# A change to a kernel

A Trainium2 kernel in raw Bass. Each change is traced through the code before it is run; then its result is given, and at the end why.

## The inputs

From the reference program:

~~~python
kernel_name = 'mk_xattn_seq_d1_seqx_r4_10e815'
~~~

The reference program's inputs, by name, type and shape:

~~~text
x: float32 [32, 256, 256]
ctx_1024: float32 [32, 256, 256]
mask_BxSxS2_bk1: bool [32, 256, 256]
L0_xattn_wq: float32 [256, 256]
L0_xattn_wk: float32 [256, 256]
L0_xattn_wv: float32 [256, 256]
L0_xattn_wo: float32 [256, 256]
L0_xattn_gamma: float32 [256]
L0_xattn_beta: float32 [256]
~~~

## The kernel

This version passes the check below. Parts that the changes do not touch are left out, as marked.

~~~python
import concourse.bass as bass
from concourse import mybir
from contextlib import ExitStack
F32 = mybir.dt.float32
F32R = mybir.dt.float32r
BF16 = mybir.dt.bfloat16
U8 = mybir.dt.uint8
U16 = mybir.dt.uint16
I32 = mybir.dt.int32
ACT = mybir.ActivationFunctionType
ALU = mybir.AluOpType
AX = mybir.AxisListType
# ... lines 13 to 19 stand in the diff
        self.t, self.c = t, c
        self.n = c if isinstance(t, int) and t == 0 else t * UNROLL + c
        self.ring = c % UNROLL
        self.side = c % 2
        self.round = c // UNROLL if isinstance(t, int) else t + c // UNROLL
        self.turn = c // 2 if isinstance(t, int) else t * (UNROLL // 2) + c // 2
    def __add__(self, n):
        return Batch(self.t, self.c + n)
    def __sub__(self, n):
        return Batch(self.t, self.c - n)
    def from_(self, n):
        return self.c >= n
    def exists(self, batches):
        return not isinstance(self.t, int) or self.c < batches
def build(nc, x, ctx_in, mask, wq, wk, wv, wo, gamma, beta, out):
    B, S, D = x.shape
    SK = ctx_in.shape[1]
    H, HD = 16, 16
    SCALE = float(HD) ** -0.5
    QT = S // P
    DT = D // P
    BK = 64
    ALL = SK // BK
    HG = P // HD
    NG = H // HG
# ... lines 45 to 51 stand in the diff
            return ctx.enter_context(nc.sbuf_tensor(name, shape, dt))
        def pb(name, shape, dt=F32):
            return ctx.enter_context(nc.psum_tensor(name, shape, dt))
        def sem(name):
            return ctx.enter_context(nc.semaphore(name))
# ... lines 57 to 64 stand in the diff
        wq_in = sb("wq_in", [P, DT, D])
        wk_in = sb("wk_in", [P, DT, D])
        wv_sb = sb("wv_sb", [P, DT, D])
        wo_sb = sb("wo_sb", [P, DT, D])
# ... lines 69 to 90 stand in the diff
        attn_raw = sb("attn_raw", [P, NG * S])
        attn = sb("attn", [P, NG * S])
        z = [sb(f"z{n}", [P, QT, D]) for n in range(2)]
# ... lines 94 to 98 left out
        shift = [sb(f"shift{n}", [P, QT]) for n in range(2)]
# ... lines 100 to 106 left out
        sc = pb("sc", [P, NP * S])
        p_x = pb("p_x", [P, 512])
# ... lines 109 to 115 stand in the diff
        s_affine = sem("s_affine")
        s_mask_in = [sem(f"s_mask_in{n}") for n in range(LOOKS)]
# ... lines 118 to 120 left out
        s_x_loaded = [sem(f"s_x_loaded{n}") for n in range(UNROLL)]
        class Way:
            def __init__(self, name, blocks):
                def sem_(what):
# ... lines 125 to 130 stand in the diff
                self.c_turned = sem_("c_turned")
                self.m_turned = sem_("m_turned")
                self.x_copied = sem_("x_copied")
                self.c_copied = sem_("c_copied")
                self.m_copied = sem_("m_copied")
                self.k_proj = sem_("k_proj")
                self.q_proj = sem_("q_proj")
                self.v_proj = sem_("v_proj")
                self.k_rounded = sem_("k_rounded")
                self.k_copied = sem_("k_copied")
                self.k_hi_spread = sem_("k_hi_spread")
# ... lines 142 to 156 stand in the diff
                self.pv_copied = sem_("pv_copied")
                self.recip = sem_("recip")
                self.attn = sem_("attn")
                self.out_mm = sem_("out_mm")
# ... lines 161 to 166 left out
                self.shift = sem_("shift")
                self.zn = sem_("zn")
# ... lines 169 to 174 stand in the diff
            for i in range(UNROLL):
                slot(Batch(0, i))
            with eng.Fori(0, B // UNROLL - 2) as t:
# ... lines 178 to 181 left out
        def take_way(eng, program):
# ... lines 183 to 185 left out
                program(last_block)
            with eng.Else():
# ... lines 188 to 196 stand in the diff
            for to, d in ((wq_in, wq), (wk_in, wk), (wv_sb, wv), (wo_sb, wo)):
                sp.dma_start(to[:, :, :], d.rearrange("(t p) n -> p t n", p=P)).then_inc(s_weights, 16)
            for i in range(UNROLL):
# ... lines 200 to 207 stand in the diff
                                 y[b.side][:, :, :]).then_inc(w.stored[b.side], 16)
                def slot(i):
                    if i.from_(UNROLL):
                        sp.wait_ge(w.z, i.n - (UNROLL - 1))
                        load_x(i)
                    load_ctx(i)
                    if i.from_(UNROLL):
                        store(i - UNROLL)
                slots(sp, slot)
                for b in range(B - UNROLL, B):
                    store(Batch(0, b))
                for n in range(2):
                    sp.wait_ge(w.stored[n], 16 * (B // 2))
            take_way(sp, program)
        @block.gpsimd
        def _(pool):
            made = [0]
            def step(ins):
                made[0] += 1
                ins.then_inc(s_const, 1)
                pool.wait_ge(s_const, made[0])
            step(pool.memset(ident[:, :], 0.0))
            step(pool.affine_select(out=ident[:, :], in_=ident[:, :], compare_op=ALU.not_equal, fill=1.0, base=0,
                                    pattern=[[-1, P]], channel_multiplier=1))
            step(pool.memset(head_rows[:, :], 1.0))
            step(pool.affine_select(out=head_rows[:, :], in_=head_rows[:, :], compare_op=ALU.is_ge, fill=0.0, base=0,
# ... lines 234 to 268 stand in the diff
                    if b.from_(2):
                        pool.wait_ge(w.zn, b.n - 1)
                    pool.tensor_tensor(rstd[m][:, :], var_eps[m][:, :], half_neg[:, :], ALU.pow).then_inc(w.rstd, 1)
                    pool.wait_ge(w.rstd, b.n + 1)
                    pool.tensor_tensor(mu_rstd[m][:, :], moments[m][:, :, 0], rstd[m][:, :],
# ... lines 274 to 279 stand in the diff
                    pool.tensor_tensor(zg[:, :, :], zn[m][:, :, :],
                                       gamma_sb[:, :].unsqueeze(1).to_broadcast([P, QT, D]),
                                       ALU.mult).then_inc(w.zg, 1)
                    pool.wait_ge(w.zg, b.n + 1)
                    if b.from_(2):
                        pool.wait_ge(w.stored[m], b.turn * 16)
# ... lines 286 to 342 stand in the diff
                        act.wait_ge(w.attn, b.n)
                    act.activation(sums[:, :], p_x[:, :], ACT.Copy).then_inc(w.sums_copied, 1)
                    act.wait_ge(w.pv, (b.n + 1) * KB)
                    act.activation(attn_raw[:, :], p_k[:, :], ACT.Copy).then_inc(w.pv_copied, 1)
                def normalise(b):
                    m = b.side
                    act.wait_ge(w.shift, b.n + 1)
                    if b.from_(2):
                        act.wait_ge(w.zg, b.n - 1)
                    for t in range(QT):
                        last = act.activation(zn[m][:, t, :], z[m][:, t, :], ACT.Identity, bias=shift[m][:, t:t + 1],
                                              scale=rstd[m][:, t:t + 1])
                    last.then_inc(w.zn, 1)
# ... lines 356 to 381 stand in the diff
                dve.tensor_reduce(least[:, n:n + 1], m_in[:, r, 0:SK - BK].bitcast(U16), AX.XY,
                                  ALU.min).then_inc(s_look, 1)
            dve.wait_ge(s_look, LOOKS)
            dve.tensor_reduce(least_row[:, :], least[:, :], AX.X, ALU.min).then_inc(s_look, 1)
            dve.wait_ge(s_look_turned, 1)
            dve.tensor_reduce(least_all[:, :], p_q[0:1, 0:P], AX.X, ALU.min).then_inc(s_look, 1)
# ... lines 388 to 420 stand in the diff
                        dve.tensor_reduce(row_max[:, kb, :], sc[:, :].rearrange("p (r c) -> p r c", c=BK), AX.X,
                                          ALU.max).then_inc(w.max_red, 1)
                    dve.wait_ge(w.max_red, (b.n + 1) * KB)
                    if KB > 1:
# ... lines 425 to 450 stand in the diff
                        last = dve.bn_stats(stats[:, t, :], z[b.side][:, t, :])
                    last.then_inc(w.stats, 1)
# ... lines 453 to 456 left out
                def variance(b):
                    m = b.side
                    for t in range(QT):
                        last = dve.bn_aggr(moments[m][:, t, :], stats[:, t, :])
                    last.then_inc(w.moments, 1)
# ... lines 462 to 492 stand in the diff
                    variance(b)
            take_way(dve, program)
        @block.tensor
        def _(pe):
            pe.wait_ge(s_const, N_CONST)
            pe.wait_ge(s_const_r, 1)
            pe.wait_ge(s_look, LOOKS + 1)
# ... lines 500 to 575 stand in the diff
                    if (b + 1).exists(B):
                        pe.wait_ge(w.x_copied, b.n + 2)
# ... lines 578 to 632 stand in the diff
                                             wo_sb[:, g, :], start=(g == 0), stop=(g == NG - 1))
                    last.then_inc(w.out_mm, 1)
# ... lines 635 to 641 left out
                def slot(i):
                    more = (i + 1).exists(B)
                    if more:
# ... lines 645 to 657 stand in the diff
                        scores(i, kb)
                        weigh(i, kb)
                    if more:
# ... lines 661 to 683 left out
~~~

## The check

Each version is built for the chip and then run in the instruction-level simulator with its race detector on. The run must end, and the outputs must be finite and agree with the reference within bounds. A version can fail by a data race, a semaphore race, a deadlock, NaN or inf, wrong values, a read of memory that it has not written, or a refusal by the build. The simulator fills memory that was never written with NaN and refuses most reads of bytes that still belong to an earlier tile. The race detector takes semaphore waits and drains, with what follows from them, as order. Queue order serves between TensorE's matmuls and transposes, except in the row-tile case below; on another engine it does not order a compute instruction's write after an earlier compute instruction's read, whatever the distance. It also counts as data races, when nothing orders them, two engines on one PSUM bank and 32-partition quadrant, reads included; two matmuls from different row tiles of one tiling mode into one bank and quadrant; and two Pool instructions in which different Q7 cores both read or both write the same 16 partitions, the cores being counted from each operand's start partition. A wait on an engine's compute instruction covers its earlier compute instructions. Most reads of SBUF or PSUM bytes last written under another tensor's name are refused, padding included.

## Change 1, to the kernel above

~~~diff
--- before.py
+++ after.py
@@ -13,7 +13,7 @@
 P = 128
 BIG = 2.0 ** 100
 EPS = 1e-5
-N_CONST = 17
+N_CONST = 15
 UNROLL = 4
 class Batch:
     def __init__(self, t, c):
@@ -45,7 +45,8 @@
     NP = H // 2
     PQ = 32
     LOOKS = 4
-    NM = BK + H
+    HH = HG // 2
+    HALF = [slice(0, BK), slice(BK, P)]
     ctx = ExitStack()
     with ctx:
         def sb(name, shape, dt=F32):
@@ -57,8 +58,8 @@
         ident = sb("ident", [P, P])
         ident_b = sb("ident_b", [P, P], BF16)
         head_rows = sb("head_rows", [P, HG])
-        spread32 = sb("spread32", [NM, NP, P])
-        spread = sb("spread", [NM, NP, P], F32R)
+        head_of_key = sb("head_of_key", [P, NG, HH, BK])
+        zeros = sb("zeros", [P, NG * S])
         ones_pair = sb("ones_pair", [P, PQ])
         half_neg = sb("half_neg", [P, QT])
         neg_one = sb("neg_one", [P, QT])
@@ -69,22 +70,22 @@
         gamma_sb = sb("gamma_sb", [P, D])
         beta_sb = sb("beta_sb", [P, D])
         x_in = [sb(f"x_in{n}", [P, QT, D]) for n in range(UNROLL)]
-        c_in = [sb(f"c_in{n}", [BK, ALL, D]) for n in range(UNROLL)]
+        c_in = sb("c_in", [P, UNROLL * ALL // 2, D])
         m_in = sb("m_in", [P, B * QT, SK], U8)
-        mask_b = [sb(f"mask_b{n}", [P, QT, SK], BF16) for n in range(2)]
+        mask_b = [sb(f"mask_b{n}", [P, QT, ALL, 2, BK], BF16) for n in range(2)]
         xT = sb("xT", [P, DT, S])
-        cT = sb("cT", [P, DT, ALL, 2, BK])
-        q_hi = [sb(f"q_hi{n}", [P, NG, S], F32R) for n in range(2)]
-        q_lo = [sb(f"q_lo{n}", [P, NG, S], F32R) for n in range(2)]
+        cT = sb("cT", [P, DT, ALL * BK])
+        q_mask = [[sb(f"q_mask{h}{n}", [P, ALL, NG, S], F32R) for n in range(2)] for h in range(2)]
+        q_max = [[sb(f"q_max{h}{n}", [P, NG, S], F32R) for n in range(2)] for h in range(2)]
+        q_rest = [[sb(f"q_rest{h}{n}", [P, NG, S], F32R) for n in range(2)] for h in range(2)]
         kT_hi = sb("kT_hi", [P, NG, ALL, BK], F32R)
         kT_lo = sb("kT_lo", [P, NG, ALL, BK], F32R)
-        k_hi = [sb(f"k_hi{n}", [P, ALL, NG, HG, BK], F32R) for n in range(2)]
-        k_lo = [sb(f"k_lo{n}", [P, ALL, NG, HG, BK], F32R) for n in range(2)]
-        v_pair = [sb(f"v_pair{n}", [P, ALL, NP, PQ]) for n in range(2)]
-        addend = [sb(f"addend{n}", [NM, ALL, S], F32R) for n in range(2)]
+        k_hi = sb("k_hi", [P, ALL, NG, HG, BK], F32R)
+        k_lo = sb("k_lo", [P, ALL, NG, HG, BK], F32R)
+        v_pair = sb("v_pair", [P, 2 * ALL, NP, PQ])
         row_max = sb("row_max", [P, ALL, QT * H])
         all_max = sb("all_max", [P, QT * H])
-        neg_max = sb("neg_max", [P, QT * H])
+        neg_max = sb("neg_max", [P, QT, 2, BK])
         probs = sb("probs", [P, NP, S])
         sums = sb("sums", [P, NG * S])
         recips = sb("recips", [P, NG * S])
@@ -109,7 +110,7 @@
         p_q = pb("p_q", [P, 512])
         p_y = pb("p_y", [P, 512])
         p_k = pb("p_k", [P, 512])
-        mask_ps = p_y[:, :].bitcast(BF16)
+        mask_ps = p_q[:, :].bitcast(BF16)
         s_const = sem("s_const")
         s_const_r = sem("s_const_r")
         s_weights = sem("s_weights")
@@ -125,6 +126,8 @@
                     return sem(f"{name}_{what}")
                 self.KB = blocks
                 self.K0 = SK - blocks * BK
+                self.TILES = (blocks + 1) // 2
+                self.PB = 2 * self.TILES // blocks
                 self.c_loaded = [sem_(f"c_loaded{n}") for n in range(UNROLL)]
                 self.mask = sem_("mask")
                 self.x_turned = sem_("x_turned")
@@ -142,15 +145,16 @@
                 self.k_lo_spread = sem_("k_lo_spread")
                 self.q_rounded = sem_("q_rounded")
                 self.q_copied = sem_("q_copied")
+                self.q_rest = sem_("q_rest")
                 self.v_copied = sem_("v_copied")
                 self.max_mm = sem_("max_mm")
                 self.max_red = sem_("max_red")
                 self.all_max = sem_("all_max")
                 self.neg_max = sem_("neg_max")
                 self.max_turned = sem_("max_turned")
-                self.max_copied = sem_("max_copied")
+                self.max_copied = [sem_(f"max_copied{n}") for n in range(2)]
                 self.score = [sem_(f"score{n}") for n in range(2)]
-                self.exp = sem_("exp")
+                self.exp = [sem_(f"exp{n}") for n in range(2)]
                 self.sums = sem_("sums")
                 self.pv = sem_("pv")
                 self.sums_copied = sem_("sums_copied")
@@ -169,6 +173,14 @@
                 self.zg = sem_("zg")
                 self.y = sem_("y")
                 self.stored = [sem_(f"stored{n}") for n in range(2)]
+            def leads(self, b):
+                return self.PB == 1 or b.side == 0
+            def tiles(self, b):
+                return (b.n if self.PB == 1 else b.turn) + 1
+            def tile(self, b):
+                return b.ring * self.TILES // self.PB
+            def blk(self, b, kb):
+                return b.side if self.PB == 2 else kb
         last_block, all_blocks = Way("last", 1), Way("all", ALL)
         block = ctx.enter_context(nc.Block())
         def slots(eng, slot):
@@ -188,9 +200,9 @@
                 program(all_blocks)
         @block.sync
         def _(sp):
-            x_v = x.rearrange("b (t p) d -> b p t d", p=P)
-            c_v = ctx_in.rearrange("b (k p) d -> b p k d", p=BK)
-            o_v = out.rearrange("b (t p) d -> b p t d", p=P)
+            x_v = x.rearrange("b (p t) d -> b p t d", t=QT)
+            c_v = ctx_in.rearrange("b (t p) d -> b p t d", p=P)
+            o_v = out.rearrange("b (p t) d -> b p t d", t=QT)
             def load_x(b):
                 sp.dma_start(x_in[b.ring][:, :, :],
                              x_v[bass.ds(b.n, 1), :, :, :].squeeze(0)).then_inc(s_x_loaded[b.ring], 16)
@@ -200,8 +212,10 @@
                 load_x(Batch(0, i))
             def program(w):
                 def load_ctx(b):
-                    sp.dma_start(c_in[b.ring][:, ALL - w.KB:, :],
-                                 c_v[bass.ds(b.n, 1), :, ALL - w.KB:, :].squeeze(0)).then_inc(w.c_loaded[b.ring], 16)
+                    rows = HALF[b.side] if w.PB == 2 else slice(0, P)
+                    sp.dma_start(c_in[rows, w.tile(b):w.tile(b) + w.TILES, :],
+                                 c_v[bass.ds(b.n, 1), (BK if w.PB == 2 else 0):, w.K0 // P:, :]
+                                 .squeeze(0)).then_inc(w.c_loaded[b.ring], 16)
                 def store(b):
                     sp.wait_ge(w.y, b.n + 1)
                     sp.dma_start(o_v[bass.ds(b.n, 1), :, :, :].squeeze(0),
@@ -234,35 +248,48 @@
                                     pattern=[[-HD, HG]], channel_multiplier=1))
             step(pool.affine_select(out=head_rows[:, :], in_=head_rows[:, :], compare_op=ALU.is_ge, fill=0.0,
                                     base=HD - 1, pattern=[[HD, HG]], channel_multiplier=-1))
-            step(pool.memset(spread32[:, :, :], 0.0))
+            step(pool.memset(head_of_key[:, :, :, :], 0.0))
             for half in range(2):
-                v = spread32[0:BK, :, half * BK:(half + 1) * BK]
-                step(pool.affine_select(out=v, in_=v, compare_op=ALU.not_equal, fill=1.0, base=0,
-                                        pattern=[[0, NP], [-1, BK]], channel_multiplier=1))
-                v = spread32[BK:NM, :, half * BK:(half + 1) * BK]
-                step(pool.affine_select(out=v, in_=v, compare_op=ALU.not_equal, fill=1.0, base=-half,
-                                        pattern=[[-2, NP], [0, BK]], channel_multiplier=1))
+                v = head_of_key[(1 - half) * BK:(1 - half) * BK + H, :, :, :]
+                step(pool.affine_select(out=v, in_=v, compare_op=ALU.not_equal, fill=1.0, base=-half * HH,
+                                        pattern=[[-HG, NG], [-1, HH], [0, BK]], channel_multiplier=1))
+            step(pool.memset(zeros[:, :], 0.0))
             step(pool.memset(ones_pair[:, :], 0.0))
             for half in range(2):
                 step(pool.memset(ones_pair[half * BK:(half + 1) * BK, half * HD:(half + 1) * HD], 1.0))
             step(pool.memset(half_neg[:, :], -0.5))
             step(pool.memset(neg_one[:, :], -1.0))
-            for n in range(2):
-                step(pool.memset(v_pair[n][:, :, :, :], 0.0))
+            step(pool.memset(v_pair[:, :, :, :], 0.0))
             pool.wait_ge(s_affine, 32)
             def program(w):
                 KB = w.KB
-                def spread_k(b):
-                    for kT, to, copied, spread_ in ((kT_hi, k_hi, w.k_rounded, w.k_hi_spread),
-                                                    (kT_lo, k_lo, w.k_copied, w.k_lo_spread)):
-                        pool.wait_ge(copied, b.n + 1)
-                        for kb in range(KB):
-                            for g in range(NG):
-                                last = pool.tensor_tensor(
-                                    to[b.side][:, kb, g, :, :],
-                                    kT[:, g, kb, :].bitcast(F32).unsqueeze(1).to_broadcast([P, HG, BK]),
-                                    head_rows[:, :].unsqueeze(2).to_broadcast([P, HG, BK]), ALU.mult)
-                        last.then_inc(spread_, 1)
+                def spread(b, kT, to, copied, spread_):
+                    pool.wait_ge(copied, w.tiles(b))
+                    if b.from_(w.PB):
+                        pool.wait_ge(w.exp[1], (b.n + 1 - w.PB) * KB)
+                    for kb in range(KB):
+                        n = w.blk(b, kb)
+                        for half in range(2):
+                            r, heads = HALF[half], slice(half * HH, (half + 1) * HH)
+                            last = pool.tensor_tensor(
+                                to[r, n, :, heads, :],
+                                kT[r, :, n, :].bitcast(F32).unsqueeze(2).to_broadcast([BK, NG, HH, BK]),
+                                head_rows[r, heads].unsqueeze(1).unsqueeze(3).to_broadcast([BK, NG, HH, BK]),
+                                ALU.mult)
+                            if half == 1:
+                                last.then_inc(spread_, 1)
+                                pool.wait_ge(spread_, b.n * KB + (kb + 1))
+                def spread_hi(b):
+                    spread(b, kT_hi, k_hi, w.k_rounded, w.k_hi_spread)
+                def spread_lo(b):
+                    spread(b, kT_lo, k_lo, w.k_copied, w.k_lo_spread)
+                def quotients(b):
+                    pool.wait_ge(w.recip, b.n + 1)
+                    if b.from_(1):
+                        pool.wait_ge(w.out_mm, b.n)
+                    pool.wait_ge(w.pv_copied, b.n + 1)
+                    pool.tensor_tensor(attn[:, :], attn_raw[:, :], recips[:, :], ALU.mult).then_inc(w.attn, 1)
+                    pool.wait_ge(w.attn, b.n + 1)
                 def scales(b):
                     m = b.side
                     pool.wait_ge(w.var, b.n + 1)
@@ -274,6 +301,7 @@
                                        ALU.mult).then_inc(w.mu_rstd, 1)
                     pool.wait_ge(w.mu_rstd, b.n + 1)
                     pool.tensor_tensor(shift[m][:, :], mu_rstd[m][:, :], neg_one[:, :], ALU.mult).then_inc(w.shift, 1)
+                    pool.wait_ge(w.shift, b.n + 1)
                 def affine(b):
                     m = b.side
                     pool.wait_ge(w.zn, b.n + 1)
@@ -286,57 +314,91 @@
                     pool.tensor_tensor(y[m][:, :, :], zg[:, :, :],
                                        beta_sb[:, :].unsqueeze(1).to_broadcast([P, QT, D]),
                                        ALU.add).then_inc(w.y, 1)
-                spread_k(Batch(0, 0))
+                spread_hi(Batch(0, 0))
+                spread_lo(Batch(0, 0))
                 def slot(i):
-                    if (i + 1).exists(B):
-                        spread_k(i + 1)
+                    more = (i + 1).exists(B)
+                    if more:
+                        spread_hi(i + 1)
+                    if i.from_(3):
+                        affine(i - 3)
+                    if i.from_(1):
+                        quotients(i - 1)
+                    if more:
+                        spread_lo(i + 1)
                     if i.from_(2):
                         scales(i - 2)
-                        affine(i - 2)
                 slots(pool, slot)
+                affine(Batch(0, B - 3))
+                quotients(Batch(0, B - 1))
                 for b in range(B - 2, B):
                     scales(Batch(0, b))
                     affine(Batch(0, b))
             take_way(pool, program)
         @block.scalar
         def _(act):
-            m_v = mask.rearrange("b (t p) k -> p (b t) k", p=P)
+            m_v = mask.rearrange("b (p t) k -> p b t k", t=QT)
             for n in range(LOOKS):
-                r = slice(n * B * QT // LOOKS, (n + 1) * B * QT // LOOKS)
-                act.dma_start(m_in[:, r, :], m_v[:, r, :]).then_inc(s_mask_in[n], 16)
+                r = slice(n * B // LOOKS, (n + 1) * B // LOOKS)
+                act.dma_start(m_in[:, r.start * QT:r.stop * QT, :].rearrange("p (b t) k -> p b t k", t=QT),
+                              m_v[:, r, :, :]).then_inc(s_mask_in[n], 16)
             act.dma_start(gamma_sb[:, :], gamma.partition_broadcast(P)).then_inc(s_affine, 16)
             act.dma_start(beta_sb[:, :], beta.partition_broadcast(P)).then_inc(s_affine, 16)
             for n in range(LOOKS):
                 act.wait_ge(s_mask_in[n], 16)
             def program(w):
-                KB, K0, KS = w.KB, w.K0, w.KB * BK
+                KB = w.KB
                 def mask_addend(b):
-                    act.activation(mask_b[b.side][:, :, 0:KS], m_in[:, bass.ds(b.n * QT, QT), K0:], ACT.Copy,
-                                   scale=-BIG).then_inc(w.mask, 1)
+                    for t in range(QT):
+                        last = act.activation(
+                            mask_b[b.side][:, t, 0:KB, :, :],
+                            m_in[:, bass.ds(b.n * QT + t, 1), w.K0:].squeeze(1).rearrange("p (k c) -> p k c", k=KB)
+                            .unsqueeze(2).to_broadcast([P, KB, 2, BK]), ACT.Copy, scale=-BIG)
+                    last.then_inc(w.mask, 1)
                 def copies(b):
-                    act.wait_ge(w.m_turned, b.n + 1)
-                    act.activation(addend[b.side][0:BK, 0:KB, :],
-                                   mask_ps[0:BK, 0:KB * S].rearrange("p (k s) -> p k s", k=KB),
-                                   ACT.Copy).then_inc(w.m_copied, 1)
-                    act.wait_ge(w.c_turned, b.n + 1)
-                    for t in range(DT):
-                        last = act.activation(
-                            cT[:, t, 0:KB, :, :],
-                            p_k[:, t * KS:(t + 1) * KS].rearrange("p (k c) -> p k c", k=KB).unsqueeze(2)
-                            .to_broadcast([P, KB, 2, BK]), ACT.Copy)
-                    last.then_inc(w.c_copied, 1)
                     act.wait_ge(w.x_turned, b.n + 1)
                     act.activation(xT[:, :, :], p_x[:, :].rearrange("p (t s) -> p t s", t=DT),
                                    ACT.Copy).then_inc(w.x_copied, 1)
+                    if w.leads(b):
+                        act.wait_ge(w.c_turned, w.tiles(b))
+                        act.activation(cT[:, :, 0:w.TILES * P],
+                                       p_k[:, 0:DT * w.TILES * P].rearrange("p (t c) -> p t c", t=DT),
+                                       ACT.Copy).then_inc(w.c_copied, 1)
+                    act.wait_ge(w.m_turned, b.n + 1)
+                    for half in range(2):
+                        r = HALF[1 - half]
+                        for g in range(NG):
+                            last = act.activation(q_mask[half][b.side][r, 0:KB, g, :],
+                                                  mask_ps[r, 0:KB * S].rearrange("p (k s) -> p k s", k=KB), ACT.Copy)
+                    last.then_inc(w.m_copied, 1)
+                def round_q(b):
+                    act.wait_ge(w.q_proj, b.n + 1)
+                    for half in range(2):
+                        r = HALF[half]
+                        for kb in range(KB):
+                            last = act.activation(q_mask[half][b.side][r, kb, :, :],
+                                                  p_q[r, :].rearrange("p (g s) -> p g s", g=NG), ACT.Copy)
+                    last.then_inc(w.q_rounded, 1)
+                def copy_q(b):
+                    act.wait_ge(w.q_rounded, b.n + 1)
+                    for half in range(2):
+                        r = HALF[half]
+                        last = act.activation(q_max[half][b.side][r, :, :],
+                                              q_mask[half][b.side][r, 0, :, :].bitcast(F32), ACT.Copy)
+                    last.then_inc(w.q_copied, 1)
+                def max_rows(b):
+                    act.wait_ge(w.max_turned, b.n + 1)
+                    act.activation(q_max[0][b.side][BK:BK + H, :, :],
+                                   p_x[BK:BK + H, 0:S].unsqueeze(1).to_broadcast([H, NG, S]),
+                                   ACT.Copy).then_inc(w.max_copied[0], 1)
                 def exps(b, kb):
                     half = NP // 2
                     for a in range(2):
                         act.wait_ge(w.score[a], b.n * KB + (kb + 1))
-                        last = act.activation(
+                        act.activation(
                             probs[:, a * half:(a + 1) * half, :],
                             sc[:, a * half * S:(a + 1) * half * S].rearrange("p (j s) -> p j s", j=half),
-                            ACT.Exp, scale=SCALE)
-                    last.then_inc(w.exp, 1)
+                            ACT.Exp, scale=SCALE).then_inc(w.exp[a], 1)
                 def attn_copies(b):
                     act.wait_ge(w.sums, b.n + 1)
                     if b.from_(1):
@@ -356,26 +418,47 @@
                 mask_addend(Batch(0, 0))
                 mask_addend(Batch(0, 1))
                 copies(Batch(0, 0))
+                round_q(Batch(0, 0))
+                copy_q(Batch(0, 0))
                 def slot(i):
-                    if (i + 1).exists(B):
+                    more = (i + 1).exists(B)
+                    if more:
                         copies(i + 1)
+                    if i.from_(3):
+                        normalise(i - 3)
+                    max_rows(i)
+                    if more:
+                        round_q(i + 1)
                     exps(i, 0)
+                    if more:
+                        copy_q(i + 1)
                     if (i + 2).exists(B):
                         mask_addend(i + 2)
-                    if i.from_(2):
-                        normalise(i - 2)
                     for kb in range(1, KB):
                         exps(i, kb)
                     attn_copies(i)
                 slots(act, slot)
-                for b in range(B - 2, B):
+                for b in range(B - 3, B):
                     normalise(Batch(0, b))
             take_way(act, program)
         @block.vector
         def _(dve):
             dve.wait_ge(s_const, N_CONST)
             dve.tensor_copy(ident_b[:, :], ident[:, :])
-            dve.tensor_copy(spread[:, :, :], spread32[:, :, :]).then_inc(s_const_r, 1)
+            for half in range(2):
+                r, heads = HALF[1 - half], slice(half * HH, (half + 1) * HH)
+                for n in range(ALL):
+                    dve.tensor_copy(k_hi[r, n, :, heads, :],
+                                    ident[r, r].unsqueeze(1).unsqueeze(2).to_broadcast([BK, NG, HH, BK]))
+                    dve.tensor_copy(k_lo[r, n, :, heads, :], head_of_key[r, :, :, :])
+            for n in range(2):
+                for half in range(2):
+                    r = HALF[1 - half]
+                    dve.tensor_copy(q_max[half][n][r, :, :], zeros[r, :].rearrange("p (g s) -> p g s", g=NG))
+                    dve.tensor_copy(q_rest[half][n][r, :, :],
+                                    zeros[r, :].rearrange("p (g s) -> p g s", g=NG))
+            last = dve.tensor_copy(neg_max[:, :, :, :], zeros[:, 0:QT * P].rearrange("p (q n c) -> p q n c", q=QT, n=2))
+            last.then_inc(s_const_r, 1)
             for n in range(LOOKS):
                 r = slice(n * B * QT // LOOKS, (n + 1) * B * QT // LOOKS)
                 dve.wait_ge(s_mask_in[n], 16)
@@ -388,33 +471,38 @@
             dve.wait_ge(s_look, LOOKS + 2)
             dve.tensor_scalar(one_block[:, :], least_all[:, :], 257.0, None, ALU.is_ge).then_inc(s_one_block, 1)
             def program(w):
-                KB, KS = w.KB, w.KB * BK
+                KB = w.KB
                 def k_copies(b):
-                    dve.wait_ge(w.k_proj, b.n + 1)
+                    dve.wait_ge(w.k_proj, w.tiles(b))
                     if b.from_(1):
-                        dve.wait_ge(w.k_lo_spread, b.n)
-                    ps = p_k[:, 0:NG * KS].rearrange("p (g k c) -> p g k c", g=NG, k=KB)
-                    hi, lo = kT_hi[:, :, 0:KB, :], kT_lo[:, :, 0:KB, :]
+                        dve.wait_ge(w.k_lo_spread, b.n * KB)
+                    n = 2 * w.TILES
+                    ps = p_k[:, 0:NG * n * BK].rearrange("p (g k c) -> p g k c", g=NG, k=n)
+                    hi, lo = kT_hi[:, :, 0:n, :], kT_lo[:, :, 0:n, :]
                     dve.tensor_copy(hi, ps).then_inc(w.k_rounded, 1)
-                    dve.wait_ge(w.k_rounded, b.n + 1)
+                    dve.wait_ge(w.k_rounded, w.tiles(b))
                     dve.tensor_tensor(lo, ps, hi.bitcast(F32), ALU.subtract).then_inc(w.k_copied, 1)
-                def q_copies(b):
-                    m = b.side
-                    dve.wait_ge(w.q_proj, b.n + 1)
-                    ps = p_q[:, :].rearrange("p (g s) -> p g s", g=NG)
-                    dve.tensor_copy(q_hi[m][:, :, :], ps).then_inc(w.q_rounded, 1)
+                def q_rests(b):
                     dve.wait_ge(w.q_rounded, b.n + 1)
-                    dve.tensor_tensor(q_lo[m][:, :, :], ps, q_hi[m][:, :, :].bitcast(F32),
-                                      ALU.subtract).then_inc(w.q_copied, 1)
+                    for half in range(2):
+                        r = HALF[half]
+                        last = dve.tensor_tensor(q_rest[half][b.side][r, :, :],
+                                                 p_q[r, :].rearrange("p (g s) -> p g s", g=NG),
+                                                 q_mask[half][b.side][r, 0, :, :].bitcast(F32), ALU.subtract)
+                    last.then_inc(w.q_rest, 1)
                 def v_copies(b):
-                    for kb in range(KB):
-                        dve.wait_ge(w.v_proj, b.n * KB + (kb + 1))
-                        for half in range(2):
-                            r = slice(half * BK, (half + 1) * BK)
-                            last = dve.tensor_copy(
-                                v_pair[b.side][r, kb, :, half * HD:(half + 1) * HD],
-                                p_y[r, 0:D].rearrange("p (j h d) -> p j h d", h=2, d=HD)[:, :, half, :])
-                        last.then_inc(w.v_copied, 1)
+                    dve.wait_ge(w.v_proj, w.tiles(b))
+                    if w.PB == 2 and b.from_(4):
+                        dve.wait_ge(w.pv, b.n - 2)
+                    for t in range(w.TILES):
+                        for n in range(2):
+                            to = b.ring + n if w.PB == 2 else b.side * ALL + 2 * t + n
+                            for half in range(2):
+                                last = dve.tensor_copy(
+                                    v_pair[HALF[half], to, :, half * HD:(half + 1) * HD],
+                                    p_y[HALF[n], t * D:(t + 1) * D]
+                                    .rearrange("p (j h d) -> p j h d", h=2, d=HD)[:, :, half, :])
+                    last.then_inc(w.v_copied, 1)
                 def maxima(b):
                     for kb in range(KB):
                         dve.wait_ge(w.max_mm, b.n * KB + (kb + 1))
@@ -425,26 +513,25 @@
                         dve.tensor_reduce(all_max[:, :], row_max[:, :, :].rearrange("p k r -> p r k"), AX.X,
                                           ALU.max).then_inc(w.all_max, 1)
                         dve.wait_ge(w.all_max, b.n + 1)
-                    dve.tensor_scalar(neg_max[:, :], all_max[:, :] if KB > 1 else row_max[:, 0, :], -BIG / 2, -1.0,
-                                      ALU.max, ALU.mult).then_inc(w.neg_max, 1)
+                    dve.tensor_scalar(neg_max[:, :, :, 0:H],
+                                      (all_max[:, :] if KB > 1 else row_max[:, 0, :])
+                                      .rearrange("p (q h) -> p q h", h=H).unsqueeze(2).to_broadcast([P, QT, 2, H]),
+                                      -BIG / 2, -1.0, ALU.max, ALU.mult).then_inc(w.neg_max, 1)
                 def max_rows(b):
                     dve.wait_ge(w.max_turned, b.n + 1)
-                    dve.tensor_copy(addend[b.side][BK:NM, 0:KB, :],
-                                    p_x[0:H, 0:S].unsqueeze(1).to_broadcast([H, KB, S])).then_inc(w.max_copied, 1)
+                    dve.tensor_copy(q_max[1][b.side][0:H, :, :],
+                                    p_x[0:H, 0:S].unsqueeze(1).to_broadcast([H, NG, S])).then_inc(w.max_copied[1], 1)
                 def residual(b):
                     dve.wait_ge(w.out_mm, b.n + 1)
                     if b.from_(2):
                         dve.wait_ge(w.zn, b.n - 1)
                     dve.tensor_tensor(z[b.side][:, :, :], p_y[:, :].rearrange("p (t d) -> p t d", t=QT),
                                       x_in[b.ring][:, :, :], ALU.add).then_inc(w.z, 1)
-                def quotients(b):
+                def reciprocals(b):
                     dve.wait_ge(w.sums_copied, b.n + 1)
+                    if b.from_(1):
+                        dve.wait_ge(w.attn, b.n)
                     dve.reciprocal(recips[:, :], sums[:, :]).then_inc(w.recip, 1)
-                    dve.wait_ge(w.recip, b.n + 1)
-                    if b.from_(1):
-                        dve.wait_ge(w.out_mm, b.n)
-                    dve.wait_ge(w.pv_copied, b.n + 1)
-                    dve.tensor_tensor(attn[:, :], attn_raw[:, :], recips[:, :], ALU.mult).then_inc(w.attn, 1)
                 def statistics(b):
                     dve.wait_ge(w.z, b.n + 1)
                     for t in range(QT):
@@ -462,31 +549,31 @@
                     dve.wait_ge(w.moments, b.n + 1)
                     dve.tensor_scalar(var_eps[m][:, :], moments[m][:, :, 1], EPS, None, ALU.add).then_inc(w.var, 1)
                 k_copies(Batch(0, 0))
-                q_copies(Batch(0, 0))
+                q_rests(Batch(0, 0))
                 v_copies(Batch(0, 0))
                 maxima(Batch(0, 0))
                 def slot(i):
                     more = (i + 1).exists(B)
-                    if more:
+                    if more and w.leads(i + 1):
                         k_copies(i + 1)
                     max_rows(i)
                     if i.from_(2):
                         residual(i - 2)
                         statistics(i - 2)
                         variance_waits(i - 2)
-                    if more:
-                        q_copies(i + 1)
+                    if i.from_(1):
+                        reciprocals(i - 1)
                     if i.from_(2):
                         variance(i - 2)
-                    if i.from_(1):
-                        quotients(i - 1)
-                    if more:
-                        v_copies(i + 1)
+                    if more:
+                        q_rests(i + 1)
+                        if w.leads(i + 1):
+                            v_copies(i + 1)
                         maxima(i + 1)
                 slots(dve, slot)
                 for b in (Batch(0, B - 2), Batch(0, B - 1)):
                     if b.c == B - 1:
-                        quotients(b)
+                        reciprocals(b)
                     residual(b)
                     statistics(b)
                     variance_waits(b)
@@ -500,76 +587,77 @@
             pe.transpose(p_q[0:1, 0:P], least_row[:, :], ident[:, :]).then_inc(s_look_turned, 1)
             pe.wait_ge(s_weights, 64)
             def program(w):
-                KB, KS = w.KB, w.KB * BK
+                KB, TK = w.KB, w.TILES * P
                 def turn(b):
                     n = b.ring
                     pe.wait_ge(s_x_loaded[n], (b.round + 1) * 16)
-                    pe.wait_ge(w.c_loaded[n], (b.round + 1) * 16)
+                    if w.leads(b):
+                        for m in range(w.PB):
+                            pe.wait_ge(w.c_loaded[n + m], (b.round + 1) * 16)
                     pe.wait_ge(w.mask, b.n + 1)
+                    if b.from_(1):
+                        pe.wait_ge(w.q_rest, b.n)
                     if b.from_(2):
                         pe.wait_ge(w.sums_copied, b.n - 1)
-                        pe.wait_ge(w.pv_copied, b.n - 1)
-                    if b.from_(1):
-                        pe.wait_ge(w.v_copied, b.n * KB)
-                    for q in range(QT):
-                        pe.transpose(p_x[:, q * P:(q + 1) * P], x_in[n][:, q, 0:P], ident[:, :])
-                    for kb in range(KB):
-                        for q in range(QT):
-                            last = pe.transpose(mask_ps[0:BK, kb * S + q * P:kb * S + (q + 1) * P],
-                                                mask_b[b.side][:, q, kb * BK:(kb + 1) * BK], ident_b[:, :])
-                    last.then_inc(w.m_turned, 1)
                     for t in range(DT):
-                        for kb in range(KB):
-                            last = pe.transpose(p_k[:, t * KS + kb * BK:t * KS + (kb + 1) * BK],
-                                                c_in[n][:, ALL - KB + kb, t * P:(t + 1) * P], ident[0:BK, 0:BK])
-                    last.then_inc(w.c_turned, 1)
-                    for t in range(1, DT):
                         for q in range(QT):
                             last = pe.transpose(p_x[:, t * S + q * P:t * S + (q + 1) * P],
                                                 x_in[n][:, q, t * P:(t + 1) * P], ident[:, :])
                     last.then_inc(w.x_turned, 1)
+                    if w.leads(b):
+                        if b.from_(2):
+                            pe.wait_ge(w.pv_copied, b.n - 1)
+                        for t in range(DT):
+                            for k in range(w.TILES):
+                                last = pe.transpose(p_k[:, t * TK + k * P:t * TK + (k + 1) * P],
+                                                    c_in[:, w.tile(b) + k, t * P:(t + 1) * P], ident[:, :])
+                        last.then_inc(w.c_turned, 1)
+                    for kb in range(KB):
+                        for q in range(QT):
+                            last = pe.transpose(mask_ps[:, kb * S + q * P:kb * S + (q + 1) * P],
+                                                mask_b[b.side][:, q, kb, :, :], ident_b[:, :])
+                    last.then_inc(w.m_turned, 1)
                 def project_k(b):
-                    pe.wait_ge(w.c_copied, b.n + 1)
+                    pe.wait_ge(w.c_copied, w.tiles(b))
                     for g in range(NG):
                         for t in range(DT):
-                            last = pe.matmul(p_k[:, g * KS:(g + 1) * KS], wk_in[:, t, g * P:(g + 1) * P],
-                                             cT[:, t, 0:KB, 0, :], start=(t == 0), stop=(t == DT - 1))
+                            last = pe.matmul(p_k[:, g * TK:(g + 1) * TK], wk_in[:, t, g * P:(g + 1) * P],
+                                             cT[:, t, 0:TK], start=(t == 0), stop=(t == DT - 1))
                     last.then_inc(w.k_proj, 1)
                 def project_q(b):
+                    pe.wait_ge(w.m_copied, b.n + 1)
                     pe.wait_ge(w.x_copied, b.n + 1)
-                    if b.from_(1):
-                        pe.wait_ge(w.q_copied, b.n)
                     for g in range(NG):
                         for t in range(DT):
                             last = pe.matmul(p_q[:, g * S:(g + 1) * S], wq_in[:, t, g * P:(g + 1) * P], xT[:, t, :],
                                              start=(t == 0), stop=(t == DT - 1))
                     last.then_inc(w.q_proj, 1)
                 def project_v(b):
-                    pe.wait_ge(w.m_copied, b.n + 1)
                     if b.from_(3):
                         pe.wait_ge(w.z, b.n - 2)
-                    for kb in range(KB):
-                        if kb:
-                            pe.wait_ge(w.v_copied, b.n * KB + kb)
+                    for k in range(w.TILES):
                         for t in range(DT):
-                            last = pe.matmul(p_y[:, 0:D], cT[:, t, kb, :, :], wv_sb[:, t, :], start=(t == 0),
-                                             stop=(t == DT - 1))
-                        last.then_inc(w.v_proj, 1)
+                            last = pe.matmul(p_y[:, k * D:(k + 1) * D], cT[:, t, k * P:(k + 1) * P], wv_sb[:, t, :],
+                                             start=(t == 0), stop=(t == DT - 1))
+                    last.then_inc(w.v_proj, 1)
                 def max_scores(b):
-                    m = b.side
+                    pe.wait_ge(w.m_copied, b.n + 1)
                     pe.wait_ge(w.q_rounded, b.n + 1)
-                    pe.wait_ge(w.k_hi_spread, b.n + 1)
+                    pe.wait_ge(w.k_hi_spread, (b.n + 1) * KB)
+                    if b.from_(1):
+                        pe.wait_ge(w.exp[1], b.n * KB)
                     for kb in range(KB):
                         if kb:
                             pe.wait_ge(w.max_red, b.n * KB + kb)
+                        n = w.blk(b, kb)
                         for q in range(QT):
                             for g in range(NG):
-                                to = sc[:, (q * NG + g) * HG * BK:(q * NG + g + 1) * HG * BK]
-                                pe.matmul(to, ident_b[:, :],
-                                          mask_b[m][:, q, kb * BK:(kb + 1) * BK].unsqueeze(1)
-                                          .to_broadcast([P, HG, BK]), start=True, stop=False)
-                                last = pe.matmul(to, q_hi[m][:, g, q * P:(q + 1) * P], k_hi[m][:, kb, g, :, :],
-                                                 start=False, stop=True)
+                                for half in range(2):
+                                    c = (q * NG + g) * HG + half * HH
+                                    last = pe.matmul(sc[:, c * BK:(c + HH) * BK],
+                                                     q_mask[half][b.side][:, kb, g, q * P:(q + 1) * P],
+                                                     k_hi[:, n, g, half * HH:(half + 1) * HH, :],
+                                                     start=True, stop=True)
                         last.then_inc(w.max_mm, 1)
                 def turn_max(b):
                     pe.wait_ge(w.neg_max, b.n + 1)
@@ -578,55 +666,55 @@
                     else:
                         pe.wait_ge(w.sums_copied, B - 1)
                     for q in range(QT):
-                        last = pe.transpose(p_x[0:H, q * P:(q + 1) * P], neg_max[:, q * H:(q + 1) * H], ident[:, :])
+                        last = pe.transpose(p_x[:, q * P:(q + 1) * P], neg_max[:, q, :, :], ident[:, :])
                     last.then_inc(w.max_turned, 1)
                 def scores(b, kb):
-                    m = b.side
+                    m, n = b.side, w.blk(b, kb)
                     if kb == 0:
-                        pe.wait_ge(w.max_copied, b.n + 1)
-                        pe.wait_ge(w.m_copied, b.n + 1)
-                        pe.wait_ge(w.k_lo_spread, b.n + 1)
+                        pe.wait_ge(w.max_copied[0], b.n + 1)
+                        pe.wait_ge(w.max_copied[1], b.n + 1)
+                        pe.wait_ge(w.k_lo_spread, (b.n + 1) * KB)
                         pe.wait_ge(w.q_copied, b.n + 1)
+                        pe.wait_ge(w.q_rest, b.n + 1)
                     else:
-                        pe.wait_ge(w.exp, b.n * KB + kb)
+                        pe.wait_ge(w.exp[1], b.n * KB + kb)
                     for j in range(NP):
                         to = sc[:, j * S:(j + 1) * S]
                         g, c = j // (NP // NG), j % (NP // NG)
-                        hi, lo = (k[m][:, kb, g, 2 * c:2 * c + 2, :] for k in (k_hi, k_lo))
-                        pe.matmul(to, spread[:, j, :], addend[m][:, kb, :], start=True, stop=False)
-                        pe.matmul(to, lo, q_hi[m][:, g, :], start=False, stop=False)
-                        pe.matmul(to, hi, q_lo[m][:, g, :], start=False, stop=False)
-                        last = pe.matmul(to, hi, q_hi[m][:, g, :], start=False, stop=True)
+                        half = 2 * c // HH
+                        hi, lo = (k[:, n, g, 2 * c:2 * c + 2, :] for k in (k_hi, k_lo))
+                        pe.matmul(to, hi, q_mask[half][m][:, kb, g, :], start=True, stop=False)
+                        pe.matmul(to, hi, q_rest[half][m][:, g, :], start=False, stop=False)
+                        last = pe.matmul(to, lo, q_max[half][m][:, g, :], start=False, stop=True)
                         if j % (NP // 2) == NP // 2 - 1:
                             last.then_inc(w.score[j // (NP // 2)], 1)
                 def weigh(b, kb):
-                    pe.wait_ge(w.exp, b.n * KB + (kb + 1))
-                    pe.wait_ge(w.v_copied, (b.n + 1) * KB)
                     if kb == 0:
-                        pe.wait_ge(w.max_copied, b.n + 1)
+                        pe.wait_ge(w.v_copied, w.tiles(b))
                         if (b + 1).exists(B):
-                            pe.wait_ge(w.k_copied, b.n + 2)
+                            if w.leads(b + 1):
+                                pe.wait_ge(w.k_copied, w.tiles(b + 1))
+                            elif b.from_(1):
+                                pe.wait_ge(w.pv_copied, b.n)
                         else:
                             pe.wait_ge(w.pv_copied, B - 1)
-                    for j in range(NP):
-                        g, c = j // (NP // NG), j % (NP // NG)
-                        last = pe.matmul(p_x[c * PQ:(c + 1) * PQ, g * S:(g + 1) * S], ones_pair[:, :],
-                                         probs[:, j, :], start=(kb == 0 and g == 0), stop=(kb == KB - 1),
-                                         skip_group_check=True)
-                    if kb == KB - 1:
-                        last.then_inc(w.sums, 1)
-                    for j in range(NP):
-                        g, c = j // (NP // NG), j % (NP // NG)
-                        last = pe.matmul(p_k[c * PQ:(c + 1) * PQ, g * S:(g + 1) * S], v_pair[b.side][:, kb, j, :],
-                                         probs[:, j, :], start=(kb == 0 and g == 0), stop=(kb == KB - 1),
-                                         skip_group_check=True)
+                    v = b.ring if w.PB == 2 else b.side * ALL + kb
+                    for g in range(NG):
+                        pe.wait_ge(w.exp[g], b.n * KB + (kb + 1))
+                        for to, left in ((p_x, None), (p_k, v_pair)):
+                            for c in range(NP // NG):
+                                j = g * (NP // NG) + c
+                                last = pe.matmul(to[c * PQ:(c + 1) * PQ, g * S:(g + 1) * S],
+                                                 ones_pair[:, :] if left is None else left[:, v, j, :],
+                                                 probs[:, j, :], start=(kb == 0 and g == 0), stop=(kb == KB - 1),
+                                                 skip_group_check=True)
+                            if left is None and g == NG - 1 and kb == KB - 1:
+                                last.then_inc(w.sums, 1)
                     last.then_inc(w.pv, 1)
                 def out_project(b):
                     pe.wait_ge(w.attn, b.n + 1)
-                    if (b + 3).exists(B):
-                        pe.wait_ge(w.m_copied, b.n + 4)
-                    if not (b + 3).exists(B):
-                        pe.wait_ge(w.v_copied, B * KB)
+                    if (b + 2).exists(B):
+                        pe.wait_ge(w.v_copied, w.tiles(b + 2))
                     for q in range(QT):
                         for g in range(NG):
                             last = pe.matmul(p_y[:, q * D:(q + 1) * D], attn[:, g * S + q * P:g * S + (q + 1) * P],
@@ -645,13 +733,13 @@
                         turn(i + 1)
                     if i.from_(2):
                         out_project(i - 2)
-                    if more:
+                    if more and w.leads(i + 1):
                         project_k(i + 1)
                     turn_max(i)
                     if more:
                         project_q(i + 1)
                     scores(i, 0)
-                    if more:
+                    if more and w.leads(i + 1):
                         project_v(i + 1)
                     weigh(i, 0)
                     for kb in range(1, KB):
~~~

### Trace

1. Hunks in order, without judgement.
- `N_CONST` 17 to 15; `NM` goes, `HH` and `HALF` arrive.
- `spread32`/`spread` become `head_of_key` and `zeros`. `c_in` becomes one tensor of `UNROLL * ALL // 2` tiles; `mask_b` doubles its keys; `q_hi/q_lo` become `q_mask/q_max/q_rest`; `k_hi`, `k_lo`, `v_pair` become single; `neg_max` is padded.
- `mask_ps` moves from `p_y` to `p_q`.
- `Way` gains `TILES`, `PB`, `leads`, `tiles`, `tile`, `blk`; `max_copied` and `exp` become pairs; `q_rest` is new.
- sync: new views, `load_ctx` into half tiles.
- Pool: constants, `spread_hi/lo`, `quotients` moved here, `affine` one slot later.
- ACT: mask layout, `copies`, `round_q`, `copy_q`, `max_rows`, two `exp` counts, `normalise(i - 3)`.
- DVE: constant rows of `k_hi`, `k_lo`, `q_max`, `q_rest`; paired `k_copies`, `v_copies`; `reciprocals`.
- PE: `turn`, projections, `max_scores`, `scores`, `weigh`, with `w.leads` gating.

2. Constants. The steps are: ident 2, head_rows 3, head_of_key 1+2, zeros 1, ones_pair 1+2, half_neg 1, neg_one 1, v_pair 1. The sum is 15, equal to `N_CONST`.

3. Shapes. HG=8, NG=2, HH=4, NP=8. `p_x` of 512 columns as `(t s)` gives S=256, QT=2. The last way has KB=1, TILES=1, `PB = 2*1//1 = 2`. With ALL=2 or 4 the all way has PB=1. Last-way tiles are `ring*1//2`: rings 0,1 use tile 0 and rings 2,3 use tile 1, and even rings occupy rows 0:64.

4. Is the mask and max algebra consistent? For half 0, rows 64:128 of `k_hi` hold an identity and `q_mask[0]` holds the mask there. Row 64+r of `head_of_key` is 1 where r = 8g+4·half+h, matching the sixteen rows written by `max_rows`. For half 1, rows 0:16 do the same. The zero rows of `q_rest` keep the second product clean. Unfilled rows of `q_max` come from `zeros`. The values agree, and every row has a writer before `s_const_r`.

5. PSUM reuse of `p_q`. Could mask transposes of b overwrite q of b-1 while it is read? `turn` has `pe.wait_ge(w.q_rest, b.n)`; `q_rests` follows `q_rounded`, so both ACT and DVE readers are done. `project_q` waits `m_copied`. Closed.

6. `p_y` in the last way. For odd i+1 `project_v` is skipped, so what orders `residual(i-2)` before `out_project(i-1)`? In slot i+1, `turn(i+2)` waits `w.q_rest` for batch i+1, and DVE issues `q_rests(i+1)` in slot i after `residual(i-2)`. A wait on that instruction covers the earlier ones.

7. Pool cores. `spread` half 1 starts at partition 64 and is served by cores counted from there, so it must be fenced from full-width work. It ends with `pool.wait_ge(spread_, ...)`. The unwaited `y` add is followed by `quotients`, which waits `w.attn`; `scales` now waits `w.shift`. The fences stand.

8. `k_hi` single copy, last way: `spread(b)` writes block `b.side` after `w.exp[1] >= b.n - 1`, so the scores of b-2 have read it. `kT_hi` is rewritten by `k_copies` only after `k_lo_spread >= b.n*KB`. This is ordered. `v_pair` indices `b.ring + n` for even rings are 0 to 3, within 2·ALL.

9. Does the paired load arrive in time? `turn(b)` of a leader now waits for two batches:
`for m in range(w.PB): pe.wait_ge(w.c_loaded[n + m], (b.round + 1) * 16)`.
- `turn(0)` needs `c_loaded[0]`, `[1]` at 16. Sync issues batches 0 to 3 in its slots 0 to 3, which hold no wait. Fine.
- Slot 1: `turn(2)` needs `[2]`, `[3]` at 16. Fine.
- Slot 3: `turn(4)`, ring 0, round 1, needs `c_loaded[0]` and `c_loaded[1]` at 32. The second increment of `c_loaded[1]` is `load_ctx` of batch 5.

10. When does sync issue batch 5? Its slot 4 runs `sp.wait_ge(w.z, i.n - (UNROLL - 1))`, which is z>=1, then `load_x(4)`, `load_ctx(4)`, then `store(0)`, which waits `w.y >= 1`. Slot 5 waits z>=2 before `load_ctx(5)`. z=2 is the increment of DVE's `residual(1)`, which waits `w.out_mm >= 2`, the increment of `out_project(1)`.

On PE, slot 3 reads `turn(i + 1)` and then `if i.from_(2): out_project(i - 2)`. So `out_project(1)` stands behind `turn(4)` in the same queue. `turn(4)` needs load 5, load 5 needs z=2, and z=2 needs `out_project(1)`. The cycle is closed.

11. Is there a second route? `store(0)` needs y of batch 0. Pool's `affine(0)` sits in slot 3 behind `spread_hi(4)`, and ACT's `normalise(0)` sits in slot 3 behind `copies(4)`, which waits `x_turned >= 5` from `turn(4)`. Since `turn(4)` takes its c waits before any transpose, sync also stands at `store(0)` and never reaches slot 5. This gives two independent cycles, neither depending on timing. The leader wait is absent only for odd batches. `B // UNROLL - 2` loop trips imply B of at least 8, so batch 5 exists.

12. The all way: PB=1, so `turn(4)` in slot 3 needs only `load_ctx(4)`, behind z>=1, from `out_project(0)` in slot 2. `turn(5)` in slot 4 needs z>=2 from slot 3, and `store(0)` before it needs `affine(0)` in slot 3, which depends only on `turn(4)`. There is no cycle there.

13. Which way runs depends on `one_block`, the test that every key pair before the last block has both mask bytes set (least >= 257). The inputs and `take_way` are left out. A kernel built around a one-block way, and a change built around pairing batches in that way, suggest the inputs reach it.

14. Other legality. `max_rows` on ACT uses partitions 64:80 and on DVE 0:16, both quadrant starts. `q_rests` has one PSUM and one SBUF input, which the Trainium skill's PSUM page allows. The `weigh` outputs at `c * PQ` are column tiles. Nothing here is refused.

15. Weighing. The values, banks and Pool fences hold. The one fault is the leader's wait for the next batch's context, while sync withholds that load until work queued behind the waiting `turn`. If the last way is taken, PE stops in slot 3 on every schedule and all engines follow. The forecast is a hang; the remaining doubt is whether the inputs take the last way.

Verdict before the run: it deadlocks (chance of passing: 17 in 100).

### Result

The version deadlocked.

~~~text
DeadlockException: Deadlock detected!
simulate(): machine quiescent with 17 timeline(s) still parked — deadlock:
  core 0 I-1476: parked on SemWait { wait: SyncWait { sync_type: semaphore, id: 120, ant_name: Some("last_x_turned"), wait_mode: sem_ge_imm, wait_value: Some(5), wait_reg: None }, receive_overhead_ns: 8 }
  core 0 I-2667: parked on SemWait { wait: SyncWait { sync_type: semaphore, id: 126, ant_name: Some("last_k_proj"), wait_mode: sem_ge_imm, wait_value: Some(3), wait_reg: None }, receive_overhead_ns: 11 }
  core 0 I-3912: parked on SemWait { wait: SyncWait { sync_type: semaphore, id: 116, ant_name: Some("last_c_loaded1"), wait_mode: sem_ge_imm, wait_value: Some(32), wait_reg: None }, receive_overhead_ns: 12 }
[cut]
~~~

## Trying a fix

Steps 9 to 11 found it: I-3912's `last_c_loaded1` at 32 is `turn(4)`'s wait for batch 5, and `last_x_turned` at 5 and `last_k_proj` at 3 wait behind it. The message is cut. The leader's sync slot must issue both loads before its store.

~~~diff
--- before.py
+++ after.py
@@ -225,5 +225,7 @@
                         sp.wait_ge(w.z, i.n - (UNROLL - 1))
                         load_x(i)
-                    load_ctx(i)
+                    if w.leads(i):
+                        for n in range(w.PB):
+                            load_ctx(i + n)
                     if i.from_(UNROLL):
                         store(i - UNROLL)
~~~

Sync slot 4 now issues contexts 4 and 5 after z>=1, from `out_project(0)`, which stands before `turn(4)`. That wait also covers `turn(0)`, the last reader of both halves and the waiter on the old counts, so the earlier load of batch 5 brings no overwrite or semaphore race. Each batch still loads once, and `load_x` keeps its own wait. The all way is unchanged. A fault hidden beyond slot 3 remains the main risk. Chance of passing: 85 in 100.

The patched version passed the check.

The run confirms that issuing both contexts in the leader's slot, ahead of `store`, ends the deadlock; the patched version was not run on a chip. The patch cures the fault, keeps the pairing and adds no wait. The pair's load still stands behind `w.z`; it could also be issued before that wait, held only by the `c_turned` count of the tile's previous pair.

## Why change 1 failed

The rule that decides the case comes from the code: each queue issues in order, so a wait can be met only if its increment needs nothing queued behind that wait. Before the change, `turn(b)` waited for the context of its own batch and of no later one. Sync issued that context in slot b, behind that slot's wait on `w.z` and the stores of earlier slots, but ahead of its own slot's `store` and of slot b+1's wait on `w.z`. A chip would hang too, since the waits themselves are unsatisfiable (not run).

The trace in hindsight. Steps 9 and 10 decided it; step 11's second cycle through `store(0)` also holds. The patched version has neither: in sync's slot 4 the pair's loads precede `store(0)` and wait only for z>=1, which `out_project(0)` on PE allows before `turn(4)`.

Step 4's "every row has a writer before `s_const_r`" is true only of the constant rows. ACT writes the mask rows of `q_mask` for each batch, and `max_scores` waits for them with `w.m_copied`; the values are not affected.

Step 12 is false where it says that `affine(0)` "depends only on `turn(4)`". In the all way `spread_hi(4)`, ahead of it on Pool, also runs `pool.wait_ge(w.exp[1], (b.n + 1 - w.PB) * KB)`, which is 4·KB, so `affine(0)` also needs `scores(3, kb)` for every block. Those stand in PE's slot 3, before `turn(5)`, so the step's conclusion that there is no cycle still holds.

Step 13 rested on left-out inputs and `take_way`; the `last_` names settle that the one-block way ran.

To carry over. When a consumer begins to wait for the next batch's load, find the producer's slot for that load and every wait before it, and check that none needs work queued behind the consumer's new wait.
